# A change to a kernel

A Trainium2 kernel in raw Bass. Each change is traced through the code before it is run; then its result is given, and at the end why.

## The inputs

From the reference program:

~~~python
kernel_name = 'mk_conv_attn_hybrid_d4_conv_nchw512_r4_86b449'
~~~

The reference program's inputs, by name, type and shape:

~~~text
x: float32 [16, 128, 32, 32]
L0_conv_conv_w: float32 [128, 8, 3, 3]
L0_conv_bn1_gamma: float32 [128]
L0_conv_bn1_beta: float32 [128]
L0_conv_bn2_gamma: float32 [128]
L0_conv_bn2_beta: float32 [128]
L0_conv_prelu_a: float32 [128]
L1_conv_w_qkv: float32 [384, 128]
L1_conv_w_dw: float32 [384, 1, 5, 5]
L1_conv_w_pw: float32 [48, 8, 8]
L1_conv_w_proj: float32 [128, 256]
L1_conv_bn_gamma: float32 [128]
L1_conv_bn_beta: float32 [128]
L2_attn_wq_s: float32 [128, 128]
L2_attn_wk_s: float32 [128, 128]
L2_attn_wv_r: float32 [128, 32]
L2_attn_wq_r: float32 [128, 128]
L2_attn_wk_ret: float32 [16, 16]
L2_attn_w_out: float32 [128, 128]
L2_ffn_router_w: float32 [11, 128]
L2_ffn_W1: float32 [6, 128, 341]
L2_ffn_b1: float32 [6, 341]
L2_ffn_W2: float32 [6, 341, 128]
L2_ffn_b2: float32 [6, 128]
L3_attn_Wq: float32 [128, 4096]
L3_attn_bq: float32 [4096]
L3_attn_Wk: float32 [128, 1024]
L3_attn_bk: float32 [1024]
L3_attn_Wv: float32 [128, 1024]
L3_attn_bv: float32 [1024]
L3_attn_Wo: float32 [1024, 128]
L3_attn_bo: float32 [128]
L3_ffn_gate_w: float32 [1, 128, 8]
L3_ffn_experts: float32 [8, 128, 128]
~~~

## The kernel

This version passes the check below. Parts that the changes do not touch are left out, as marked.

~~~python
from contextlib import ExitStack
import concourse.bass as bass
from concourse import mybir
F32 = mybir.dt.float32
BF16 = mybir.dt.bfloat16
ALU = mybir.AluOpType
ACT = mybir.ActivationFunctionType
AX = mybir.AxisListType
C = 128
B = 16
HW = 32
N = HW * HW
T = B * N
CH = 512
NCH = T // CH
EPS = 1e-5
class Chain:
    def __init__(self, eng, sem, base=0):
        self.eng, self.sem, self.base, self.n = eng, sem, base, 0
    def __call__(self, ins):
        self.n += 1
        ins.then_inc(self.sem, 1)
        self.eng.wait_ge(self.sem, self.base + self.n)
class Mem:
# ... lines 25 to 33 left out
    def sb(self, name, shape, dt=F32):
        return self.ctx.enter_context(self.nc.sbuf_tensor(f"{self.tag}_{name}", shape, dt))
    def ps(self, name, shape, dt=F32):
        return self.ctx.enter_context(self.nc.psum_tensor(f"{self.tag}_{name}", shape, dt))
    def sem(self, name):
        self.sems.append(self.nc.alloc_semaphore(f"{self.tag}_{name}"))
        return self.sems[-1]
# ... lines 41 to 54 left out
        s = m.sem("step")
# ... lines 56 to 73 left out
def phase_conv(nc, K, D, X):
    P = HW + 2
    TAPS = 9
    CIN = 8
    NW = CIN * TAPS
    with Mem(nc, "conv") as m:
        Y = m.sb("Y", [C, T])
# ... lines 81 to 101 left out
        rg_ready, s1_ready, s2_ready, sw_ready = (m.sem(x) for x in ("rg_ready", "s1_ready", "s2_ready", "sw_ready"))
# ... lines 103 to 117 left out
            def _(sp):
                for q in range(4):
                    sp.dma_start(X[:, q * 4 * N:(q + 1) * 4 * N].rearrange("c (b n) -> c b n", n=N),
                                 D["x"][4 * q:4 * q + 4].rearrange("b c n -> c b n")).then_inc(x_in[q], 16)
                with sp.Fori(0, B) as b:
                    sp.wait_ge(acc_saved, 2 * b + 4)
                    sp.dma_start(D["conv"][:, bass.ds(b * N, N)], Y[:, bass.ds(b * N, N)]).then_inc(y_out, 16)
                sp.wait_ge(y_out, 16 * B)
# ... lines 126 to 295 left out
        for t, (py, px) in enumerate(PATTERN):
# ... lines 297 to 305 left out
def wait_if(eng, sem, value):
    if not isinstance(value, int) or value > 0:
        eng.wait_ge(sem, value)
# ... lines 309 to 322 left out
TAPS = 25
# ... lines 324 to 330 left out
def phase_linatt(nc, K, D, X):
    with Mem(nc, "la") as m:
# ... lines 333 to 368 left out
        w_in = m.sem("w_in")
# ... lines 370 to 406 left out
        with nc.Block() as block:
            @block.sync
            def _(sp):
                def residual(b):
                    for h in range(2):
                        wait_if(sp, x_final, 2 * b + h - 1)
                        sp.dma_start(res[h][:, :], D["conv"][:, bass.ds(b * N + h * CH, CH)]).then_inc(res_in[h], 16)
# ... lines 414 to 598 left out
            def _(v):
# ... lines 600 to 602 left out
                def sums(b):
                    for h in range(2):
                        v.wait_ge(linear, 2 * b + h + 1)
                        v.scalar_tensor_tensor(res[h][:, :], half(b, h), resid[:, bass.ds(b, 1)], res[h][:, :], ALU.mult, ALU.add)\
                         .then_inc(summed, 1)
                    for h in range(2):
                        v.wait_ge(summed, 4 * b + h + 1)
                        v.tensor_tensor(half(b, h), half(b, h), res[h][:, :], ALU.add).then_inc(summed, 1)
# ... lines 611 to 620 left out
                v.wait_ge(w_in, 80)
# ... lines 622 to 697 left out
            def _(a):
                def lines(b):
                    a.wait_ge(shift_ready, b + 1)
                    for h in range(2):
                        a.wait_ge(res_in[h], 16 * b + 16)
                        a.activation(res[h][:, :], res[h][:, :], ACT.Identity, bias=shift[:, :],
                                     scale=resid[:, 2 * B + 1:2 * B + 2]).then_inc(linear, 1)
                def negatives(b):
                    for h in range(2):
                        a.wait_ge(summed, 4 * b + h + 3)
                        a.activation(res[h][:, :], res[h][:, :], ACT.Relu, scale=-1.0).then_inc(negative, 1)
# ... lines 709 to 712 left out
                def project(b, u):
                    n = acc_project(b)
                    for c in range(6):
# ... lines 716 to 723 left out
                        a.copy(interior(u, p, 16 * h, 16), acc[(c + 2) % 4][:, :].rearrange("c (y x) -> c y x", x=HW)).then_inc(acc_saved, 1)
                def chunk(b, c, last):
# ... lines 726 to 730 left out
                    else:
                        if h == 0:
                            wait_if(a, tp_ready, tp_aggregate(b - 1, False) + 2 * part + 2 if not isinstance(b, int) or b else 0)
                        a.copy(agg[:, part, cols], acc[c][:, :]).then_inc(acc_saved, 1)
                def work(step, b, last):
                    if step[0] == "tp":
# ... lines 737 to 744 left out
                        else:
                            a.copy(vT[:, lo:hi, 0:C], tp[c % 2][:, 0:hi - lo, :]).then_inc(tp_saved, 1)
                    elif step[0] == "nr":
                        h = step[1]
                        a.wait_ge(rb_ready, 2 * b + h + 1)
                        for z in range(2):
                            wait_if(a, o_ready, 4 * b + 2 * h + z - 1)
                            a.copy(recs[z][:, :], rb[z][:, :]).then_inc(recs_ready, 1)
                    elif step[0] == "y":
# ... lines 754 to 757 left out
                        a.copy(y[h][:, :], yp[:, :]).then_inc(y_saved, 1)
# ... lines 759 to 778 left out
def phase_linatt_norm(nc, K, D, X):
    with Mem(nc, "lan") as m:
# ... lines 781 to 784 left out
        S, T0, V = (cv[:, i:i + 1] for i in range(3))
# ... lines 786 to 789 left out
        W = 2 * N
        NT = T // W
        with nc.Block() as block:
            @block.sync
            def _(sp):
                def load(k, u):
                    sp.dma_start(y[u][:, :], D["proj"][:, bass.ds(k * W, W)]).then_inc(y_in[u], 16)
                load(0, 0)
                load(1, 1)
                with sp.Fori(1, NT // 2) as i:
                    for u in range(2):
                        sp.wait_ge(sum_ready, 2 * i + u - 1)
                        load(2 * i + u, u)
            @block.gpsimd
            def _(g):
                for i, name in enumerate(("bn_gamma", "bn_beta")):
                    g.dma_start(par[:, i:i + 1], col(D["L1_conv_" + name])).then_inc(par_in, 16)
                g.wait_ge(var_ready, 1)
                step = Chain(g, pool)
                rsqrt_eps(g, step, K, S, mv[:, 1:2], EPS)
                g.sem_inc(s_ready, 1)
# ... lines 811 to 827 left out
            def _(a):
                a.wait_ge(coef_ready, 1)
                with a.Fori(0, NT // 2) as i:
                    for u in range(2):
                        a.wait_ge(y_in[u], 16 * i + 16)
                        a.activation(y[u][:, :], y[u][:, :], ACT.Identity, bias=T0, scale=S).then_inc(lin_ready, 1)
def over(eng, total, step, r=2, peel=1):
    for n in range(r * peel):
        step(n, n % r, False)
    with eng.Fori(peel, total // r - 1) as i:
        for u in range(r):
            step(r * i + u, u, False)
    for n in range(total - r, total):
        step(n, n % r, n == total - 1)
def ahead(n, r=2):
    return not isinstance(n, int) or n + r < NCH
class LayerNorm:
    def __init__(self, m, K, X, r=2):
        self.K, self.X, self.r = K, X, r
        self.xs = [m.sb(f"ln_xs{u}", [C, CH]) for u in range(r)]
        self.xt = [m.sb(f"ln_xt{u}", [C, 4, C]) for u in range(r)]
        self.st = [m.sb(f"ln_st{u}", [C, 4, 6]) for u in range(r)]
        self.mv = [m.sb(f"ln_mv{u}", [C, 4, 2]) for u in range(r)]
        self.ab = [m.sb(f"ln_ab{u}", [C, 2, 4]) for u in range(r)]
        self.front = [m.ps(f"ln_front{u}", [C, 4, C]) for u in range(r)]
        self.back = m.ps("ln_back", [C, CH])
        self.staged = [m.sem(f"ln_staged{u}") for u in range(r)]
        self.front_ready, self.stat, self.mv_ready, self.gp, self.ab_ready, self.xt_ready, self.back_ready, self.saved = (
            m.sem("ln_" + x) for x in ("front_ready", "stat", "mv_ready", "gp", "ab_ready", "xt_ready", "back_ready", "saved"))
    def sync(self, sp, n, u):
        wait_if(sp, self.front_ready, n - self.r + 1)
        sp.dma_start(self.xs[u][:, :], self.X[:, bass.ds(n * CH, CH)]).then_inc(self.staged[u], 16)
    def tensor_front(self, pe, n, u):
        pe.wait_ge(self.staged[u], (16 // self.r) * (n - u) + 16)
        wait_if(pe, self.xt_ready, n - self.r + 1)
        for r in range(4):
            last = pe.transpose(self.front[u][:, r, :], self.xs[u][:, r * C:(r + 1) * C], self.K["ident"][:, :])
        last.then_inc(self.front_ready, 1)
    def tensor_back(self, pe, n, u):
        pe.wait_ge(self.xt_ready, n + 1)
        wait_if(pe, self.saved, n)
        for r in range(4):
            last = pe.transpose(self.back[:, r * C:(r + 1) * C], self.xt[u][:, r, :], self.K["ident"][:, :])
# ... lines 871 to 882 stand in the diff
    def gpsimd(self, g, n, u):
        g.wait_ge(self.mv_ready, n + 1)
        wait_if(g, self.xt_ready, n - self.r + 1)
        rstd, shift = self.ab[u][:, 0, :], self.ab[u][:, 1, :]
        g.tensor_tensor(rstd, self.mv[u][:, :, 1], self.K["eps"][:, :], ALU.add).then_inc(self.gp, 1)
        g.wait_ge(self.gp, 3 * n + 1)
        g.tensor_tensor(rstd, rstd, self.K["neghalf"][:, 0:4], ALU.pow).then_inc(self.gp, 1)
        g.wait_ge(self.gp, 3 * n + 2)
        g.tensor_tensor(shift, self.mv[u][:, :, 0], rstd, ALU.mult).then_inc(self.gp, 1)
        g.wait_ge(self.gp, 3 * n + 3)
        g.tensor_tensor(shift, shift, self.K["negone"][:, :], ALU.mult).then_inc(self.ab_ready, 1)
    def scalar(self, a, n, u, used=None):
        a.wait_ge(self.ab_ready, n + 1)
        wait_if(a, self.back_ready, n - self.r + 1)
        if used is not None:
            used(n, u)
        for r in range(4):
            last = a.activation(self.xt[u][:, r, :], self.front[u][:, r, :], ACT.Identity,
                                bias=self.ab[u][:, 1, r:r + 1], scale=self.ab[u][:, 0, r:r + 1])
        last.then_inc(self.xt_ready, 1)
    def vector_save(self, v, n, out):
        v.wait_ge(self.back_ready, n + 1)
        v.tensor_copy(out, self.back[:, :]).then_inc(self.saved, 1)
SH = 8
DH = 16
RH = 2
# ... lines 909 to 914 left out
def phase_attn_prep(nc, K, D, X):
    R = 4
    with Mem(nc, "ap") as m:
        ln = LayerNorm(m, K, X)
# ... lines 919 to 929 left out
        w_in, pool, m_ready, w_ready, wu_mm = (m.sem(x) for x in ("w_in", "pool", "m_ready", "w_ready", "wu_mm"))
# ... lines 931 to 935 left out
        with nc.Block() as block:
            @block.sync
            def _(sp):
                for dst, src in ((wq, "wq_s"), (wk, "wk_s"), (wqr, "wq_rT"), (wkr, "wk_retT")):
                    sp.dma_start(dst[:, :], D[src]).then_inc(w_in, 16)
                sp.dma_start(wuv[:, C:C + RVW], D["wv_r"]).then_inc(w_in, 16)
# ... lines 942 to 948 left out
                for w in range(R):
                    sp.wait_ge(z_out[w], 16 * NCH // R)
                    sp.wait_ge(u_out[w], 16 * NCH // R)
# ... lines 952 to 962 left out
                def step(n, w, last):
                    ln.gpsimd(g, n, w % 2)
                    if not isinstance(n, int) or n > 1:
                        lows(n - 2, (w - 2) % R)
# ... lines 967 to 970 left out
            def _(pe):
# ... lines 972 to 974 left out
                pe.wait_ge(w_in, 80)
                def step(n, u, last):
# ... lines 977 to 979 left out
                    pe.wait_ge(ln.saved, n + 1)
# ... lines 981 to 993 left out
            def _(v):
                step = Chain(v, vec)
                v.wait_ge(w_in, 80)
# ... lines 997 to 1001 left out
                def step(n, w, last):
                    u = w % 2
                    wait_if(v, uv_ready, 2 * n - 2)
                    ln.vector_save(v, n, xc[u][:, :])
                    if not isinstance(n, int) or n > 0:
                        results(n - 1, (w - 1) % R)
                    if ahead(n):
                        ln.vector_stats(v, n + 2, u)
# ... lines 1010 to 1024 left out
            def _(a):
                def step(n, w, last):
# ... lines 1027 to 1032 left out
                    for z in range(2):
                        a.wait_ge(z_ready, 2 * n + z + 1)
                        wait_if(a, z_out[w], 16 // R * (n - w))
                        a.activation(part[w][:, z, 0, :], pz[z][:, :], ACT.Copy, scale=SCALE if z == 0 else 1.0).then_inc(high, 1)
                def mids(n, w):
                    for z in range(2):
                        a.wait_ge(left1, 2 * n + z + 1)
                        a.copy(part[w][:, z, 1, :], left[w][z][:, :]).then_inc(mid, 1)
# ... lines 1041 to 1093 left out
def phase_attn(nc, K, D, X):
# ... lines 1095 to 1099 left out
    with Mem(nc, "at") as m:
# ... lines 1101 to 1104 left out
        sums = m.sb("sums", [C, 4, CH])
# ... lines 1106 to 1118 left out
        S = [m.ps(f"S{u}", [C, CH]) for u in range(RING)]
        num = m.ps("num", [C, CH])
        den = m.ps("den", [C, CH])
        w_in, const_ready = m.sem("w_in"), m.sem("const_ready")
# ... lines 1123 to 1132 left out
        post_step, sim_ready, e_ready, esum_ready, rsum_ready, out_ready = (
            m.sem(x) for x in ("post_step", "sim_ready", "e_ready", "esum_ready", "rsum_ready", "out_ready"))
# ... lines 1135 to 1140 left out
        def side_at(b, what, last=False):
# ... lines 1142 to 1153 left out
        def side_free(b, at):
# ... lines 1155 to 1158 left out
            before = SIDE0 if is_first(b) else SIDE3 if tail else SIDE1 if isinstance(b, int) and b == 1 else SIDE2
# ... lines 1160 to 1164 left out
        with nc.Block() as block:
# ... lines 1166 to 1217 left out
            def _(g):
# ... lines 1219 to 1225 left out
                def retrieve(b, h, part, tokens):
# ... lines 1227 to 1230 left out
                    pv = prod[:, :, :].rearrange("p i (s r d) -> p (i s) r d", r=RH, d=DH)
# ... lines 1232 to 1367 left out
            def _(v):
                def drain(w, b, u, at, bank):
# ... lines 1370 to 1430 left out
            def _(a):
# ... lines 1432 to 1450 left out
                def softmax2(job):
# ... lines 1452 to 1455 left out
                    a.activation(sim[:, :, :], sim[:, :, :], ACT.Exp, scale=-SCALE).then_inc(e_ready, 1)
                def slot(b, u, last):
# ... lines 1458 to 1460 left out
                    for k in range(STEPS):
                        saved = None
                        if k % 8 < 2 and (k >= 8 or not first):
                            saved = (b, k // 8 - 1, k % 8) if k >= 8 else (b - 1, 3, k % 8)
# ... lines 1465 to 1476 left out
def phase_norm(nc, K, X, Y, tag, tokens=None, sums=None, early=None):
    with Mem(nc, tag) as m:
        R = 4
        ln = LayerNorm(m, K, X, R)
        tok_out = [m.sem(f"tok_out{u}") for u in range(R)]
        with nc.Block() as block:
            @block.sync
            def _(sp):
                over(sp, NCH, lambda n, u, last: ln.sync(sp, n, u), R)
            @block.gpsimd
            def _(g):
                over(g, NCH, lambda n, u, last: ln.gpsimd(g, n, u), R)
            @block.scalar
            def _(a):
                def step(n, u, last):
# ... lines 1492 to 1494 left out
                    wait_if(a, tok_out[u], 16 // R * (n - u))
                    ln.scalar(a, n, u)
                    a.wait_ge(ln.xt_ready, n + 1)
                    a.dma_start(tokens[bass.ds(n * CH, CH), :].rearrange("(r p) c -> p r c", p=C), ln.xt[u][:, :, :])\
                     .then_inc(tok_out[u], 16)
# ... lines 1500 to 1502 left out
                if tokens is not None:
                    for u in range(R):
                        a.wait_ge(tok_out[u], 16 * NCH // R)
            @block.tensor
            def _(pe):
                def step(n, u, last):
                    ln.tensor_back(pe, n, u)
                    if ahead(n, R):
                        ln.tensor_front(pe, n + R, u)
                for n in range(R):
                    ln.tensor_front(pe, n, n)
                over(pe, NCH, step, R)
            @block.vector
            def _(v):
                def step(n, u, last):
                    if sums is None:
                        ln.vector_save(v, n, Y[:, bass.ds(n * CH, CH)])
                    else:
                        v.wait_ge(ln.back_ready, n + 1)
                        v.tensor_scalar(Y[:, bass.ds(n * CH, CH)], ln.back[:, :], 1.0, None, ALU.mult, ALU.add,
                                        accum_out=sums[:, bass.ds(n, 1)]).then_inc(ln.saved, 1)
# ... lines 1524 to 1541 left out
def phase_router(nc, K, D, sums, wcol, b2w):
    with Mem(nc, "rt") as m:
# ... lines 1544 to 1560 left out
        w_in, vec, pe_s, act, rev_ready = (m.sem(x) for x in ("w_in", "vec", "pe", "act", "rev_ready"))
        mean_ready, max_ready, wt_ready, w11_ready, ew_ready = (
            m.sem(x) for x in ("mean_ready", "max_ready", "wt_ready", "w11_ready", "ew_ready"))
        NM, SUM, V1, V2, R1, S = (cv[:, i:i + 1] for i in range(6))
        with nc.Block() as block:
            @block.sync
            def _(sp):
                for dst, src in ((rw, "router_wT"), (pwx, "pwx"), (pw6, "pw6"), (b2, "ffn_b2")):
                    sp.dma_start(dst[:, :], D[src]).then_inc(w_in, 16)
            @block.gpsimd
            def _(g):
                g.iota(rev[:, :], pattern=[[-1, NP11]], base=NP11, channel_multiplier=0,
                       allow_small_or_imprecise_dtypes=True).then_inc(rev_ready, 1)
            @block.tensor
            def _(pe):
                pe.wait_ge(w_in, 64)
# ... lines 1577 to 1579 left out
                pe.transpose(pt[:, :], t1[:, :], K["ident"][0:B, 0:B]).then_inc(pe_s, 1)
# ... lines 1581 to 1587 left out
            def _(a):
                a.wait_ge(max_ready, 1)
                a.activation(p[:, :], pl[:, :], ACT.Exp, bias=NM, accum_out=SUM).then_inc(act, 1)
# ... lines 1591 to 1627 left out
def phase_ffn(nc, K, D, X, Y, wcol, b2w):
    R = 4
    LEAD = 2
    with Mem(nc, "ff") as m:
# ... lines 1632 to 1638 left out
        w_in, w2_ready, h_mm, h_ready, h_used, o_mm, x_ready = (
            m.sem(x) for x in ("w_in", "w2_ready", "h_mm", "h_ready", "h_used", "o_mm", "x_ready"))
        ITEMS = 2 * FT
        with nc.Block() as block:
            @block.sync
            def _(sp):
                sp.dma_start(w1[:, :, :], D["W1"]).then_inc(w_in, 16)
                sp.dma_start(w2[:, :, :], D["W2"]).then_inc(w_in, 16)
                sp.dma_start(b1[:, :], D["b1"]).then_inc(w_in, 16)
            @block.tensor
            def _(pe):
                pe.wait_ge(w_in, 48)
# ... lines 1651 to 1655 left out
                def batch(b, u, last):
                    pe.wait_ge(w2_ready, b + 1)
                    for j in range(ITEMS):
# ... lines 1659 to 1663 left out
                        if f == 0:
                            wait_if(pe, x_ready, 2 * b + half - 1)
# ... lines 1666 to 1672 left out
            def _(a):
                a.wait_ge(w_in, 48)
# ... lines 1675 to 1682 left out
            def _(v):
                v.wait_ge(w_in, 48)
                def scale(b, u):
                    wait_if(v, h_used, ITEMS * (b - 1))
                    v.tensor_tensor(w2s[u][:, :, :], w2[:, :, :],
                                    wcol[:, :, bass.ds(b, 1)].to_broadcast([C, FT, C]), ALU.mult).then_inc(w2_ready, 1)
                def batch(b, u, last):
                    for half in range(2):
                        v.wait_ge(h_used, ITEMS * b + FT * (half + 1))
                        xb = X[:, bass.ds(b * N + half * CH, CH)]
                        v.scalar_tensor_tensor(xb, po[half][:, :], b2w[:, bass.ds(b, 1)], xb, ALU.add, ALU.add)\
                         .then_inc(x_ready, 1)
                        if half == 0 and not last:
                            scale(b + 1, 1 - u)
                scale(0, 0)
                over_batches(v, batch)
G8 = 8
H4 = 4
def gqa_weights(m):
    W = {"wk": m.sb("wk", [C, G8, C]), "wqT": m.sb("wqT", [C, G8 * H4, C]), "wvT": m.sb("wvT", [C, G8, C]),
         "wo": m.sb("wo", [C, G8, C]), "bkT": m.sb("bkT", [C, G8]), "bvT": m.sb("bvT", [C, G8]),
         "bqT": m.sb("bqT", [C, G8 * H4]), "bo": m.sb("bo", [C, 1])}
    return W, m.sem("w_in")
def gqa_load(eng, D, W, w_in):
    for dst, src in (("wk", "Wk"), ("wqT", "WqT"), ("wvT", "WvT"), ("wo", "Wo")):
# ... lines 1708 to 1714 stand in the diff
        wk, wqT, wvT, wo = (W[x] for x in ("wk", "wqT", "wvT", "wo"))
        bkT, bvT, bqT, bo = (W[x] for x in ("bkT", "bvT", "bqT", "bo"))
        xsum = m.sb("xsum", [C, B])
        ksum = m.sb("ksum", [C, G8, B])
        bk_ = m.sb("bqk", [C, GH, B])
        sw = m.sb("sw", [C, B, GH])
        sb_ = m.sb("sbias", [C, B, GH])
# ... lines 1722 to 1754 stand in the diff
                pe.wait_ge(xs_ready, 1)
                for g in range(G8):
                    last = pe.matmul(pc[:, g * B:(g + 1) * B], wk[:, g, :], xsum[:, :], start=True, stop=True)
                last.then_inc(k_mm, 1)
# ... lines 1759 to 1805 stand in the diff
                v.wait_ge(w_in, 128)
                step0(v.reduce_sum(xsum[:, :], sums[:, :].rearrange("c (b h) -> c b h", h=2), AX.X))
                v.sem_inc(xs_ready, 1)
                step0(v.tensor_scalar(bkT[:, :], bkT[:, :], float(N), None, ALU.mult))
                v.wait_ge(k_mm, 1)
                step0(v.tensor_tensor(ksum[:, :, :], pc[:, 0:G8 * B].rearrange("p (g b) -> p g b", b=B),
                                      bkT[:, :].rearrange("p (g o) -> p g o", o=1).to_broadcast([C, G8, B]), ALU.add))
                v.sem_inc(ks_ready, 1)
                for g in range(G8):
                    last = v.tensor_tensor(bk_[:, g * H4:(g + 1) * H4, :],
                                           ksum[:, g:g + 1, :].to_broadcast([C, H4, B]),
                                           bqT[:, g * H4:(g + 1) * H4].rearrange("p (g o) -> p g o", o=1).to_broadcast([C, H4, B]), ALU.mult)
                step0(last)
                v.sem_inc(ks_ready, 1)
                step0(v.memset(base[:, 0:C], 0.0))
                step0(v.tensor_copy(base[:, C:C + 1], bo[:, :]))
# ... lines 1822 to 1852 stand in the diff
                                                  ALU.mult, ALU.add))
                    v.sem_inc(a_ready, 1)
                def residual(b, u):
                    for h in range(2):
                        v.wait_ge(o_mm, 2 * b + h + 1)
# ... lines 1858 to 1878 stand in the diff
NT = T // C
CLIP = 1e-10
def phase_route(nc, K, D, Y, ids, places, ws):
    with Mem(nc, "sk") as m:
        gw = m.sb("gw", [C, 32])
        gT = [m.sb(f"gT{u}", [C, CH]) for u in range(2)]
        G = m.sb("G", [C, NT, E8])
        GE = m.sb("GE", [C, E8, NT])
        tmp = m.sb("tmp", [C, NT, E8])
        tmpE = m.sb("tmpE", [C, E8, NT])
# ... lines 1889 to 1898 left out
        earlier = m.sb("earlier", [C, C])
# ... lines 1900 to 1908 left out
        need, need_here, first, end = (m.sb(x, [C, 1]) for x in ("need", "need_here", "first", "end"))
# ... lines 1910 to 1949 left out
        with nc.Block() as block:
            @block.sync
            def _(sp):
                sp.wait_ge(const_ready, 1)
                sp.dma_start(gw[:, 0:E8], D["gate_w"]).then_inc(g_in, 16)
                sp.wait_ge(const_ready, 2)
                for k in range(NT // 16):
                    sp.dma_start(D["res"].rearrange("(p t) c -> p t c", p=C)[:, 16 * k:16 * k + 16, :],
                                 zeros[:, :, :]).then_inc(zero_out, 16)
                sp.wait_ge(zero_out, 16 * (NT // 16))
# ... lines 1960 to 1974 left out
            def _(pe):
                pe.wait_ge(g_in, 16)
                def step(n, u, last):
                    wait_if(pe, g_copied, n - 1)
                    for j in range(4):
                        done = pe.matmul(pp[u][32 * j:32 * j + 32, :], gw[:, :],
                                         Y[:, bass.ds((4 * n + j) * CH, CH)], start=True, stop=True)
                    done.then_inc(g_mm, 1)
                    if not isinstance(n, int) or n:
                        tokens(n - 1, 1 - u)
                def tokens(n, u):
# ... lines 1986 to 1993 left out
                for i in range(ITERS):
                    pe.wait_ge(part_ready, i + 1)
                    pe.matmul(pr, K["ones"][:, :], part[:, :], start=True, stop=True).then_inc(sum_mm, 1)
# ... lines 1997 to 2030 left out
            def _(a):
                def step(n, u, last):
                    a.wait_ge(g_mm, n + 1)
                    wait_if(a, g_tp, n - 1)
                    a.copy(gT[u][:, :], pp[u]).then_inc(g_copied, 1)
                over(a, NG4, step)
                a.wait_ge(cgT_ready, 2)
                a.copy(cgL[:, CH:N], cgT[:, 1, :]).then_inc(cgL_ready, 1)
                a.wait_ge(chosen_ready, 1)
                a.copy(chosen_b[:, :], chosen[:, :]).then_inc(chosen_copied, 1)
                a.wait_ge(rank_ready, 1)
                a.copy(rank_b[:, :], rank[:, :]).then_inc(rank_copied, 1)
            @block.vector
            def _(v):
                step = Chain(v, vec)
                step(v.reduce_sum(emask[:, :], K["ident"][:, :].rearrange("p (s e) -> p e s", e=E8), AX.X))
                v.tensor_copy(same_e[:, :].rearrange("p (s e) -> p s e", e=E8),
                              emask[:, :].rearrange("p (o e) -> p o e", o=1).to_broadcast([C, 16, E8])).then_inc(masks_ready, 1)
# ... lines 2049 to 2144 left out
def phase_experts(nc, K, D, X, ids, places, ws):
    TI = N // C
    with Mem(nc, "ex") as m:
# ... lines 2148 to 2159 left out
        x_mm, x_ready = m.sem("x_mm"), m.sem("x_ready")
        with nc.Block() as block:
# ... lines 2162 to 2173 left out
            def _(sp):
                sp.dma_start(ew[:, :, :], D["experts"]).then_inc(e_in, 16)
                sp.wait_ge(added, 16 * E8)
                def step(b, u, last):
                    wait_if(sp, x_mm, 2 * b - 6)
                    sp.dma_start(rows[u][:, :, :], D["res"].rearrange("(p t) c -> p t c", p=C)[:, bass.ds(b * TI, TI), :])\
                      .then_inc(rows_in[u], 16)
                over(sp, B, step, 4)
            @block.tensor
            def _(pe):
                for e in range(E8):
                    pe.wait_ge(got_in, 16 * E8)
                    wait_if(pe, t_saved, e - 1)
                    pe.transpose(pt[e % 2][:, :], got[:, e, :], K["ident"][:, :]).then_inc(t_ready, 1)
# ... lines 2188 to 2192 left out
                def step(b, u, last):
                    pe.wait_ge(rows_in[u], 4 * (b - u) + 16)
                    for h in range(2):
                        wait_if(pe, x_ready, 2 * b + h - 3)
                        for r in range(4):
                            done = pe.transpose(px[u % 2][h][:, r, :], rows[u][:, 4 * h + r, :], K["ident"][:, :])
                        done.then_inc(x_mm, 1)
                over(pe, B, step, 4)
            @block.vector
            def _(v):
# ... lines 2203 to 2208 left out
                def step(b, u, last):
                    for h in range(2):
                        v.wait_ge(x_mm, 2 * b + h + 1)
                        xb = X[:, bass.ds(b * N + h * CH, CH)]
                        v.tensor_tensor(xb, xb, px[u][h][:, :, :].rearrange("p r c -> p (r c)"), ALU.add).then_inc(x_ready, 1)
                over(v, B, step)
            @block.scalar
            def _(a):
                def step(b, u, last):
                    a.wait_ge(x_ready, 2 * b + 2)
                    a.dma_start(D["out"][bass.ds(b, 1)].rearrange("o c n -> c (o n)"), X[:, bass.ds(b * N, N)]).then_inc(out[u], 16)
                over(a, B, step)
                for u in range(2):
                    a.wait_ge(out[u], 16 * B // 2)
def build(nc, D):
    with ExitStack() as ctx:
        def sb(name, shape, dt=F32):
            return ctx.enter_context(nc.sbuf_tensor(name, shape, dt))
        K = {"ident": sb("ident", [C, C]), "ones": sb("ones", [C, C]),
             "neghalf": sb("neghalf", [C, C]), "mask8": sb("mask8", [C, C]),
             "eps": sb("eps", [C, 4]), "negone": sb("negone", [C, 4]),
             "stats": sb("bnstats", [C, NCH, 6]), "resid": sb("resid", [C, 2 * B + 2])}
        X = sb("X", [C, T])
        D["conv"] = nc.dram_tensor("conv", [C, T], F32).ap()
        D["proj"] = nc.dram_tensor("proj", [C, T], F32).ap()
        D["qk"] = nc.dram_tensor("qk", [2, 3, C, T], BF16).ap()
        D["tokens"] = nc.dram_tensor("tokens", [T, C], F32).ap()
        D["res"] = nc.dram_tensor("res", [T, C], F32).ap()
        D["u"] = nc.dram_tensor("u", [C, T // C, C + RVW], F32).ap()
        phase_constants(nc, K)
        phase_conv(nc, K, D, X)
        phase_linatt(nc, K, D, X)
        phase_linatt_norm(nc, K, D, X)
        phase_attn_prep(nc, K, D, X)
        phase_attn(nc, K, D, X)
        with Mem(nc, "ffn") as m:
            Y = m.sb("Y", [C, T])
            wcol, b2w = m.sb("wcol", [C, FT, B]), m.sb("b2w", [C, B])
            sums = m.sb("sums", [C, NCH])
# ... lines 2248 to 2264 stand in the diff
    import numpy as np
    x = {k: np.asarray(v) for k, v in inputs.items()}
    w = x["L0_conv_conv_w"]
    out = {"x": x["x"].reshape(B, C, N),
           "conv_w": w.reshape(C, 72),
           "conv_wt": np.tile(w.reshape(C, 8, 9).transpose(1, 2, 0), (16, 1, 1))}
    for k in ("bn1_gamma", "bn1_beta", "bn2_gamma", "bn2_beta", "prelu_a"):
        out["L0_conv_" + k] = x["L0_conv_" + k]
    out["w_qkvT"] = x["L1_conv_w_qkv"].reshape(16, 3, 8, C).transpose(3, 1, 0, 2).reshape(C, 3, C)
    w = x["L1_conv_w_proj"].reshape(C, 2, C).transpose(2, 1, 0)
# ... lines 2275 to 2282 left out
    out["wq_rT"] = x["L2_attn_wq_r"].T
    out["wk_retT"] = np.tile(x["L2_attn_wk_ret"].T, (8, 8))
    out["router_wT"] = x["L2_ffn_router_w"].T
# ... lines 2286 to 2290 left out
    out["b1"] = np.pad(x["L2_ffn_b1"].reshape(-1), (0, pad)).reshape(FT, C).T
    out["W2"] = np.pad(x["L2_ffn_W2"].reshape(E6 * F, C), ((0, pad), (0, 0))).reshape(FT, C, C).transpose(1, 0, 2)
    out["Wk"] = x["L3_attn_Wk"].reshape(C, G8, C)
# ... lines 2294 to 2308 left out
    arrays, D = {}, {}
    for name, a in data.items():
        arrays[f"in_{name}_dram"] = a
        D[name] = nc.dram_tensor(f"in_{name}_dram", a.shape, mybir.dt.from_np(a.dtype), kind="ExternalInput").ap()
# ... lines 2313 to 2316 left out
~~~

## The check

Each version is built for the chip and then run in the instruction-level simulator with its race detector on. The run must end, and the outputs must be finite and agree with the reference within bounds. A version can fail by a data race, a semaphore race, a deadlock, NaN or inf, wrong values, a read of memory that it has not written, or a refusal by the build. The simulator fills memory that was never written with NaN and refuses most reads of bytes that still belong to an earlier tile. The race detector takes semaphore waits and drains, with what follows from them, as order. Queue order serves between TensorE's matmuls and transposes, except in the row-tile case below; on another engine it does not order a compute instruction's write after an earlier compute instruction's read, whatever the distance. It also counts as data races, when nothing orders them, two engines on one PSUM bank and 32-partition quadrant, reads included; two matmuls from different row tiles of one tiling mode into one bank and quadrant; and two Pool instructions in which different Q7 cores both read or both write the same 16 partitions, the cores being counted from each operand's start partition. A wait on an engine's compute instruction covers its earlier compute instructions. Most reads of SBUF or PSUM bytes last written under another tensor's name are refused, padding included.

## Change 1, to the kernel above

~~~diff
--- before.py
+++ after.py
@@ -871,12 +871,12 @@
         last.then_inc(self.back_ready, 1)
     def vector_stats(self, v, n, u):
         v.wait_ge(self.front_ready, n + 1)
+        wait_if(v, self.ab_ready, n - self.r + 1)
         for r in range(4):
             last = v.bn_stats(self.st[u][:, r, :], self.front[u][:, r, :])
         last.then_inc(self.stat, 1)
         v.wait_ge(self.stat, 1)
         v.wait_ge(self.stat, n + 1)
-        wait_if(v, self.ab_ready, n - self.r + 1)
         for r in range(4):
             last = v.bn_aggr(self.mv[u][:, r, :], self.st[u][:, r, :])
         last.then_inc(self.mv_ready, 1)
@@ -1708,7 +1708,7 @@
         eng.dma_start(W[dst][:, :, :], D[src]).then_inc(w_in, 16)
     for name in ("bkT", "bvT", "bqT", "bo"):
         eng.dma_start(W[name][:, :], D[name]).then_inc(w_in, 16)
-def phase_gqa(nc, K, D, X, Y, W, w_in, sums):
+def phase_gqa_norm(nc, K, D, X, Y, W, w_in, sums, tokens):
     GH = G8 * H4
     TL = N // C
     with Mem(nc, "gq") as m:
@@ -1722,33 +1722,74 @@
         vo = m.sb("vo", [C, G8, C + 1])
         base = m.sb("base", [C, C + 1])
         ys = [m.sb(f"ys{u}", [C, N]) for u in range(2)]
-        sc = m.sb("sc", [C, TL, GH])
+        sc = [m.sb(f"sc{u}", [C, TL, GH]) for u in range(2)]
         red = m.sb("red", [C, TL * H4])
         wsum = m.sb("wsum", [C, G8])
         A = [m.sb(f"A{u}", [C, C + 1]) for u in range(2)]
         top = m.sb("top", [C, TL * H4])
-        pa = m.ps("pa", [C, CH])
+        ln = LayerNorm(m, K, X, 2)
+        pa, pv = ln.back, ln.front
         pc = m.ps("pc", [C, CH])
-        pv = [m.ps(f"pv{h}", [C, 4, C]) for h in range(2)]
-        psc = m.ps("psc", [C, TL, GH])
-        pws = m.ps("pws", [C, TL, GH])
+        back = [ln.back, pc]
+        tok_out = [m.sem("tok_out0"), m.sem("tok_out1")]
+        psc = [m.ps(f"psc{u}", [C, TL, GH]) for u in range(2)]
         po = [m.ps(f"po{h}", [C, CH]) for h in range(2)]
         vec, xs_ready, ks_ready = (m.sem(x) for x in ("vec", "xs_ready", "ks_ready"))
         k_mm, vo_mm, sw_mm, sb_mm, bvo_mm = (m.sem(x) for x in ("k_mm", "vo_mm", "sw_mm", "sb_mm", "bvo_mm"))
-        sw_ready, sb_ready = m.sem("sw_ready"), m.sem("sb_ready")
+        sw_ready, sb_ready, wsum_ready = m.sem("sw_ready"), m.sem("sb_ready"), m.sem("wsum_ready")
         y_in = [m.sem("y_in0"), m.sem("y_in1")]
         s_mm, sub_ready, e_ready, w_ready, ws_mm, a_ready, o_mm, x_ready, dstep = (
             m.sem(x) for x in ("s_mm", "below_max", "e_ready", "w_ready", "ws_mm", "a_ready", "o_mm", "x_ready", "dstep"))
-        NW = 3 + 1 + G8
+        NW = 3 + G8
         def y_count(b, u):
             return (b // 2 + 1) * 16 if isinstance(b, int) else 8 * b + (16 - 8 * u)
+        def among(n):
+            return not isinstance(n, int) or 0 <= n < NCH
+        def pipeline(eng, step, drain):
+            for s in range(4):
+                step(s, s % 2, False)
+            with eng.Fori(2, B // 2 - 2) as i:
+                for u in range(2):
+                    step(2 * i + u, u, False)
+            for s in range(B - 4, B + drain):
+                step(s, s % 2, s >= B - 1)
+        def before(b, end):
+            return not isinstance(b, int) or b < end
         with nc.Block() as block:
             @block.sync
             def _(sp):
-                def step(b, u, last):
+                def images(b, u):
                     wait_if(sp, s_mm, b - 1)
                     sp.dma_start(ys[u][:, :], Y[:, bass.ds(b * N, N)]).then_inc(y_in[u], 16)
-                over(sp, B, step)
+                def chunk_in(n, u):
+                    if isinstance(n, int) and n < 2:
+                        sp.wait_ge(x_ready, n + 1)
+                    else:
+                        sp.wait_ge(ln.mv_ready, n - 1)
+                    sp.dma_start(ln.xs[u][:, :], X[:, bass.ds(n * CH, CH)]).then_inc(ln.staged[u], 16)
+                def chunk_out(n, u):
+                    sp.wait_ge(ln.xt_ready, n + 1)
+                    sp.dma_start(tokens[bass.ds(n * CH, CH), :].rearrange("(r p) c -> p r c", p=C), ln.xt[u][:, :, :])\
+                      .then_inc(tok_out[u], 16)
+                def step(s, u, last):
+                    if before(s + 3, B):
+                        images(s + 3, 1 - u)
+                    if among(2 * s - 2):
+                        chunk_in(2 * s - 2, 0)
+                    if among(2 * s - 5):
+                        chunk_out(2 * s - 5, 1)
+                    if among(2 * s - 1):
+                        chunk_in(2 * s - 1, 1)
+                    if among(2 * s - 4):
+                        chunk_out(2 * s - 4, 0)
+                for b in range(3):
+                    images(b, b % 2)
+                pipeline(sp, step, 3)
+                for u in range(2):
+                    sp.wait_ge(tok_out[u], 16 * NCH // 2)
+            @block.gpsimd
+            def _(g):
+                over(g, NCH, lambda n, u, last: ln.gpsimd(g, n, u))
             @block.tensor
             def _(pe):
                 pe.wait_ge(w_in, 128)
@@ -1759,47 +1800,79 @@
                 for g in range(G8):
                     last = pe.matmul(pv[g // 4][:, g % 4, :], wvT[:, g, :], wo[:, g, :], start=True, stop=True)
                 last.then_inc(vo_mm, 1)
+                for g in range(G8):
+                    last = pe.matmul(psc[1][:, 0, g:g + 1], wo[:, g, :], bvT[:, g:g + 1], start=True, stop=True)
+                last.then_inc(bvo_mm, 1)
                 pe.wait_ge(ks_ready, 1)
                 for i in range(GH):
                     last = pe.matmul(pa[:, i * B:(i + 1) * B], wqT[:, i, :], ksum[:, i // H4, :], start=True, stop=True)
                 last.then_inc(sw_mm, 1)
                 pe.wait_ge(ks_ready, 2)
                 pe.matmul(pc[:, :], K["ones"][:, :], bk_[:, :, :].rearrange("p i b -> p (i b)"), start=True, stop=True).then_inc(sb_mm, 1)
-                for g in range(G8):
-                    last = pe.matmul(pws[:, 0, g:g + 1], wo[:, g, :], bvT[:, g:g + 1], start=True, stop=True)
-                last.then_inc(bvo_mm, 1)
                 pe.wait_ge(sw_ready, 1)
                 pe.wait_ge(sb_ready, 1)
                 def scores(b, u):
                     pe.wait_ge(y_in[u], y_count(b, u))
-                    wait_if(pe, sub_ready, b)
-                    pe.matmul(psc[:, :, :], K["ident"][:, :], sb_[:, bass.ds(b, 1), :].to_broadcast([C, TL, GH]),
+                    wait_if(pe, wsum_ready, b - 1)
+                    pe.matmul(psc[u][:, :, :], K["ident"][:, :], sb_[:, bass.ds(b, 1), :].to_broadcast([C, TL, GH]),
                               start=True, stop=False)
                     for t in range(TL):
-                        last = pe.matmul(psc[:, t, :], ys[u][:, t * C:(t + 1) * C], sw[:, bass.ds(b, 1), :].rearrange("p o g -> p (o g)"),
+                        last = pe.matmul(psc[u][:, t, :], ys[u][:, t * C:(t + 1) * C], sw[:, bass.ds(b, 1), :].rearrange("p o g -> p (o g)"),
                                          start=False, stop=(t == TL - 1))
                     last.then_inc(s_mm, 1)
-                def sums(b):
+                def sums(b, u):
                     pe.wait_ge(w_ready, b + 1)
-                    pe.matmul(pws[:, :, :], K["ones"][:, :], sc[:, :, :], start=True, stop=True).then_inc(ws_mm, 1)
+                    pe.matmul(psc[u][:, :, :], K["ones"][:, :], sc[u][:, :, :], start=True, stop=True).then_inc(ws_mm, 1)
                 scores(0, 0)
-                sums(0)
                 scores(1, 1)
-                def step(b, u, last):
-                    if not isinstance(b, int) or b + 2 < B:
-                        scores(b + 2, u)
+                sums(0, 0)
+                def outputs(b, u):
                     pe.wait_ge(a_ready, b + 1)
                     for h in range(2):
                         wait_if(pe, x_ready, 2 * b - 1 + h)
                         pe.matmul(po[h][:, :], A[u][:, 0:C], Y[:, bass.ds(b * N + h * CH, CH)], start=True, stop=True).then_inc(o_mm, 1)
-                    if not last:
-                        sums(b + 1)
-                over(pe, B, step)
+                def channels(n, u):
+                    pe.wait_ge(ln.xt_ready, n + 1)
+                    wait_if(pe, ln.saved, n - 1)
+                    for r in range(4):
+                        last = pe.transpose(back[u][:, r * C:(r + 1) * C], ln.xt[u][:, r, :], K["ident"][:, :])
+                    last.then_inc(ln.back_ready, 1)
+                def step(s, u, last):
+                    if among(2 * s - 4):
+                        ln.tensor_front(pe, 2 * s - 4, 0)
+                    if among(2 * s - 6):
+                        channels(2 * s - 6, 0)
+                    if before(s + 2, B):
+                        scores(s + 2, u)
+                    if before(s, B):
+                        outputs(s, u)
+                    if among(2 * s - 3):
+                        ln.tensor_front(pe, 2 * s - 3, 1)
+                    if among(2 * s - 5):
+                        channels(2 * s - 5, 1)
+                    if before(s + 1, B) and not last:
+                        sums(s + 1, 1 - u)
+                pipeline(pe, step, 3)
             @block.scalar
             def _(a):
-                with a.Fori(0, B) as b:
+                def powers(b, u):
                     a.wait_ge(sub_ready, b + 1)
-                    a.activation(sc[:, :, :], sc[:, :, :], ACT.Exp, scale=C ** -0.5).then_inc(e_ready, 1)
+                    a.activation(sc[u][:, :, :], sc[u][:, :, :], ACT.Exp, scale=C ** -0.5).then_inc(e_ready, 1)
+                def normal(n, u, save_n):
+                    if among(save_n):
+                        a.wait_ge(ln.back_ready, save_n + 1)
+                    if among(n):
+                        wait_if(a, tok_out[u], 8 * (n - u))
+                        ln.scalar(a, n, u)
+                    if among(save_n):
+                        a.copy(Y[:, bass.ds(save_n * CH, CH)], back[u][:, :]).then_inc(ln.saved, 1)
+                def step(s, u, last):
+                    if before(s + 1, B) and not last:
+                        powers(s + 1, 1 - u)
+                    normal(2 * s - 5, 1, 2 * s - 7)
+                    normal(2 * s - 4, 0, 2 * s - 6)
+                powers(0, 0)
+                pipeline(a, step, 4)
             @block.vector
             def _(v):
                 step0 = Chain(v, vec)
@@ -1822,31 +1895,32 @@
                 v.wait_ge(vo_mm, 1)
                 for h in range(2):
                     step0(v.tensor_copy(vo[:, 4 * h:4 * h + 4, 0:C], pv[h][:, :, :]))
+                v.wait_ge(bvo_mm, 1)
+                step0(v.tensor_copy(vo[:, :, C], psc[1][:, 0, 0:G8]))
                 for dst, src, mm, ready in ((sw, pa, sw_mm, sw_ready), (sb_, pc, sb_mm, sb_ready)):
                     v.wait_ge(mm, 1)
                     for h in range(H4):
                         step0(v.tensor_copy(dst[:, :, h * G8:(h + 1) * G8],
                                             src[:, :].rearrange("p (g h b) -> p h b g", h=H4, b=B)[:, h, :, :]))
                     v.sem_inc(ready, 1)
-                v.wait_ge(bvo_mm, 1)
-                step0(v.tensor_copy(vo[:, :, C], pws[:, 0, 0:G8]))
-                scv = sc[:, :, :].rearrange("p t (h g) -> p (t h) g", g=G8)
-                pscv = psc[:, :, :].rearrange("p t (h g) -> p (t h) g", g=G8)
-                def below_max(b, st):
+                scv = [x[:, :, :].rearrange("p t (h g) -> p (t h) g", g=G8) for x in sc]
+                pscv = [x[:, :, :].rearrange("p t (h g) -> p (t h) g", g=G8) for x in psc]
+                def below_max(b, u, st):
                     v.wait_ge(s_mm, b + 1)
-                    st(v.reduce_max(top[:, :], pscv, AX.X))
-                    wait_if(v, ws_mm, b)
-                    v.tensor_tensor(scv, pscv, top[:, :].rearrange("p (t o) -> p t o", o=1).to_broadcast([C, TL * H4, G8]),
+                    st(v.reduce_max(top[:, :], pscv[u], AX.X))
+                    wait_if(v, ws_mm, b - 1)
+                    v.tensor_tensor(scv[u], pscv[u], top[:, :].rearrange("p (t o) -> p t o", o=1).to_broadcast([C, TL * H4, G8]),
                                     ALU.subtract).then_inc(sub_ready, 1)
-                def weights(b, st):
+                def weights(b, u, st):
                     v.wait_ge(e_ready, b + 1)
-                    st(v.reduce_sum(red[:, :], scv, AX.X))
+                    st(v.reduce_sum(red[:, :], scv[u], AX.X))
                     st(v.reciprocal(red[:, :], red[:, :]))
-                    v.tensor_tensor(scv, scv, red[:, :].rearrange("p (t o) -> p t o", o=1).to_broadcast([C, TL * H4, G8]),
+                    v.tensor_tensor(scv[u], scv[u], red[:, :].rearrange("p (t o) -> p t o", o=1).to_broadcast([C, TL * H4, G8]),
                                     ALU.mult).then_inc(w_ready, 1)
                 def mixing(b, u, st):
                     v.wait_ge(ws_mm, b + 1)
-                    st(v.reduce_sum(wsum[:, :], pws[:, :, :].rearrange("p t (h g) -> p g (t h)", g=G8), AX.X))
+                    v.reduce_sum(wsum[:, :], psc[u][:, :, :].rearrange("p t (h g) -> p g (t h)", g=G8), AX.X).then_inc(wsum_ready, 1)
+                    v.wait_ge(wsum_ready, b + 1)
                     wait_if(v, o_mm, 2 * b - 2)
                     for g in range(G8):
                         st(v.scalar_tensor_tensor(A[u][:, :], vo[:, g, :], wsum[:, g:g + 1], A[u][:, :] if g else base[:, :],
@@ -1858,21 +1932,27 @@
                         xb = X[:, bass.ds(b * N + h * CH, CH)]
                         v.scalar_tensor_tensor(xb, po[h][:, :], A[u][:, C:C + 1], xb, ALU.add, ALU.add).then_inc(x_ready, 1)
                 st = Chain(v, dstep)
-                below_max(0, st)
-                weights(0, st)
+                below_max(0, 0, st)
+                weights(0, 0, st)
                 FIRST = st.n
-                def step(b, u, last):
-                    st = Chain(v, dstep, NW * b + FIRST)
-                    if not last:
-                        below_max(b + 1, st)
-                    if not isinstance(b, int) or b:
-                        residual(b - 1, 1 - u)
-                    mixing(b, u, st)
-                    if not last:
-                        weights(b + 1, st)
+                def step(s, u, last):
+                    if not isinstance(s, int) or s:
+                        residual(s - 1, 1 - u)
+                    st = Chain(v, dstep, NW * s + FIRST)
+                    if before(s + 1, B):
+                        below_max(s + 1, 1 - u, st)
+                    if before(s, B):
+                        mixing(s, u, st)
+                    if among(2 * s - 4):
+                        ln.vector_stats(v, 2 * s - 4, 0)
+                    if before(s + 1, B):
+                        weights(s + 1, 1 - u, st)
                         assert st.n == NW
-                over(v, B, step)
-                residual(B - 1, 1)
+                    if among(2 * s - 3):
+                        ln.vector_stats(v, 2 * s - 3, 1)
+                pipeline(v, step, 1)
+                for n in range(NCH - 2, NCH):
+                    ln.vector_stats(v, n, n % 2)
 E8 = 8
 ITERS = 8
 TOP = N // E8
@@ -2248,17 +2328,15 @@
             phase_norm(nc, K, X, Y, "n2", sums=sums)
             phase_router(nc, K, D, sums, wcol, b2w)
             phase_ffn(nc, K, D, X, Y, wcol, b2w)
-        with Mem(nc, "gqa") as m:
+        with Mem(nc, "late") as m:
             Y = m.sb("Y", [C, T])
-            sums = m.sb("sums", [C, NCH])
-            W, w_in = gqa_weights(m)
-            phase_norm(nc, K, X, Y, "n3", sums=sums, early=lambda a: gqa_load(a, D, W, w_in))
-            phase_gqa(nc, K, D, X, Y, W, w_in, sums)
-        with Mem(nc, "moe") as m:
-            Y = m.sb("Y", [C, T])
+            with Mem(nc, "gqa") as mg:
+                sums = mg.sb("sums", [C, NCH])
+                W, w_in = gqa_weights(mg)
+                phase_norm(nc, K, X, Y, "n3", sums=sums, early=lambda a: gqa_load(a, D, W, w_in))
+                phase_gqa_norm(nc, K, D, X, Y, W, w_in, sums, D["tokens"])
             ids, places = (m.sb(x, [C, E8], mybir.dt.int32) for x in ("ids", "places"))
             ws = m.sb("ws", [C, E8])
-            phase_norm(nc, K, X, Y, "n4", D["tokens"])
             phase_route(nc, K, D, Y, ids, places, ws)
             phase_experts(nc, K, D, X, ids, places, ws)
 def layout(inputs):
~~~

### Trace

1. Hunks in order.
   - `vector_stats`: the wait on `ab_ready` moves ahead of `bn_stats`.
   - `phase_gqa` becomes `phase_gqa_norm` with `tokens`.
   - Allocations: two `sc`, two `psc`, no `pws`, a `LayerNorm` with r=2; `pa, pv` alias `ln.back, ln.front`; `back = [ln.back, pc]`; `tok_out`, `wsum_ready`; `NW = 3 + G8`; helpers `among`, `pipeline`, `before`.
   - Sync gets image loads plus chunk loads and stores. Pool runs `ln.gpsimd`.
   - Tensor: the bvT product moves to `psc[1]`, and steps mix fronts, channels, scores, outputs and sums.
   - Scalar: exps, normalisation, saves into Y. Vector: reordered step with stats.
   - `build`: one Y in `late`, with `gqa` nested and the n4 norm gone.

2. Space. PSUM holds ln.back 1, front 2, pc 1, psc 2, po 2: eight banks, which fits exactly. `psc` is 8*32*4 = 1024 bytes. Could the two share a bank? The passing version left `mixing(b-1)` reading `pws` unordered against `scores(b+1)` writing `psc`. The two went through the same kind of allocation, and a shared bank would have failed there, so small tensors get separate banks. SBUF: X and Y 128 KiB, constants about 3, weights about 28, phase buffers about 23, ln about 9. That is near 191 KiB against roughly 208.

3. Setup aliases. `front` holds the vo products, read by `step0(v.tensor_copy(vo...` ; `psc[1]` holds bvo, read after `bvo_mm`; `pa` and `pc` are read in the sw/sb loop. All these copies are chained before the `sw_ready` and `sb_ready` increments. PE waits on both before any score or transpose, so every reuse is behind its readers, and the reads use the names that were written.

4. Loop coverage. `pipeline` gives s=0..3, Fori i=2..5 (s=4..11), then s=12 to B+drain-1.
   - PE drain 3, up to 18: fronts 30, 31 at s=17; channels 30, 31 at s=18.
   - ACT drain 4, up to 19: chunk 30 at s=17, chunk 31 at s=18, save 31 at s=19.
   - DVE up to 16: stats 28, 29, then 30, 31 from the tail loop.
   - SP up to 18: loads 30, 31 at s=16; stores 30 at s=17 and 31 at s=18.
   - Scores reach 15 at s=13; sums and powers reach 15 at s=14, where `last` is False.
   - Final `tok_out` is 16 stores * 16 = 256, matching `16 * NCH // 2`. Inside Fori the smallest index is 2*4-7=1, so assuming `among` true for expressions is sound.

5. Does `chunk_in` read finished X? Chunks 0 and 1 wait for `x_ready` 1 and 2. Chunk 2 waits for `mv_ready` 1, and stats(0) runs in DVE step 2 after `residual(1)`, which wrote chunks 2 and 3. In general stats(2s-4) and stats(2s-3) follow residual(s-1), which wrote 2s-2 and 2s-1. A wait on an engine's compute instruction covers its earlier compute instructions. The last case, chunk 30, waits on stats(28) in step 16 after residual(15). The xs slot is free as well, since stats(n-2) waited for `front_ready`.

6. psc and sc slots. `scores(b)` waits `wsum_ready` >= b-1, so the reduce of mixing(b-2) on the same slot is over. `sums(b,u)` overwrites the scores after `w_ready` b+1, which follows both DVE reads through sub and exp. DVE then reads after `ws_mm`. `below_max(b)` waits `ws_mm` >= b-1, so sums(b-2) has read `sc[u]`. The ident matmul with start=True covers all 256 columns before the accumulating ones, so interleaved use of the bank loses no partial sum.

7. Same-engine DVE hazards, as queue order does not order a write after a read.
   - `top` at b: the subtract of b-1 finished before ACT's exp, whose `e_ready` weights(b-1) awaited.
   - `red`: mixing(s) awaited `ws_mm` s+1, which follows w_ready s+1, before weights(s+1).
   - `wsum`: its eight readers are chained.
   - `A[u]` at mixing(s): o_mm 2s, awaited in residual(s-1), implies x_ready 2s-2, hence residual(s-2) has read column C.
   - `st[u]`: the moved wait gives `ab_ready` n-1, which follows bn_aggr(n-2), and the same wait protects `mv[u]`.
   - Chain counts: below_max 1, mixing 8, weights 2 = 11 = NW; FIRST = 3.

8. Does the moved wait hang the other users? In attn_prep `vector_save(n)` precedes `vector_stats(n+2)`; it needs back_ready n+1, which implies ab_ready n+1, the awaited value. The n2 and n3 save steps also wait for back_ready n+1. Their call of `vector_stats` is among the left-out lines; the tensor side runs R=4 ahead, and with that lead the awaited value is again n+1.

9. Deadlock in the merged step s.
   - DVE residual(s-1), below_max(s+1) and mixing(s) need only PE step s-1 (outputs, scores, sums).
   - PE front(2s-4) needs chunk_in from SP step s-1 and xt of 2s-6 from ACT step s-1; channels(2s-6) needs save 2s-8, ACT step s-1. Then scores(s+2) needs mixing(s) and images(s+2), which opens SP step s-1.
   - ACT powers(s+1) needs below_max(s+1); normal(2s-5) needs stats of DVE step s-1, channels(2s-7) of PE step s-1, and store 2s-7 of SP step s-1.
   - PE front(2s-3) and channels(2s-5) need xt 2s-5 and save 2s-7, both in that first ACT part. DVE stats(2s-3) follows.
   - ACT normal(2s-4) needs stats(2s-4), placed before weights, and channels(2s-6), placed before scores. SP then runs on stats and xt of step s.
   No edge points forward. At s=2 and 3, absent items only remove edges.

10. Layer-norm buffers. `xt[u]`: `back_ready` n-1 and `tok_out[u]` >= 8*(n-u); n=2 gives 16, n=3 gives 16. `front[u]` rewrite waits xt_ready n-1, after both DVE and ACT reads. `back[u]`: channels(n) waits saved >= n-1, meaning chunk n-2. DVE and ACT reads of one front bank are separated by mv_ready and ab_ready, so the bank-collision rule of the Trainium skill's PSUM page holds. `staged` gives 16k+16 for chunk 2k+u.

11. Y is now overwritten in place. The save of chunk n waits back_ready n+1, reached through xt, stats, front, staged and x_ready from the output matmul that read Y chunk n. The image DMA ended before PE passed `y_in`. Images later in Y are disjoint. phase_route then reads `late_Y`, all 32 chunks written.

12. DMA semaphores: each new load or store on a slot is issued only after its predecessor's count was awaited (staged by PE, then mv; tok_out by ACT, then xt), so no wait mixes two transfers. GpSimd touches only SBUF.

13. Forecast: a pass. The riskiest new access is the ACT copy into Y while that Y still feeds images and outputs, closed by `a.wait_ge(ln.back_ready, save_n + 1)`. Next is the indirect X ordering through `ln.mv_ready`, closed by residual standing first in the DVE step. What remains uncertain is the left-out code of `Mem` and the expression limits of the builder.

Verdict before the run: it passes the check (chance of passing: 85 in 100).

### Result

The version passed the check. It also gave the right result on a Trainium2 chip.

## Why change 1 passed

A near version failed with a data race:

~~~text
PsumBankConflict: PSUM bank conflict (core 0): DVE READ(gq_psc) and the earlier PE WRITE(gq_psc) both use PSUM bank 4, partitions 0-31, and nothing orders them: the earlier instruction is PE instruction #14226 and engine DVE is only synchronized with PE instructions through #14217.
Prior Instruction I-23290 :  PE Matmult out=[dt.float32@gq_psc_set+480:[[512, 128], [1, 32]]] in=[dt.float32@gq_sw_set+32:[[512, 128], [1, 32]], dt.float32@gq_ys1_set+896:[[1024, 128], [1, 128]]] start_tensor_calc=False stop_tensor_calc=True tile_size=(128, 128) tile_position=(0, 0)  update:S[gq_s_mm]++1
[cut]
~~~

From that version to this one (the hunks that bear on the fault; 2 others are left out):

~~~diff
--- before.py
+++ after.py
@@ -1733,14 +1733,13 @@
         back = [ln.back, pc]
         tok_out = [m.sem("tok_out0"), m.sem("tok_out1")]
-        psc = m.ps("psc", [C, 2, TL, GH])
-        pws = m.ps("pws", [C, TL, GH])
+        psc = [m.ps(f"psc{u}", [C, TL, GH]) for u in range(2)]
         po = [m.ps(f"po{h}", [C, CH]) for h in range(2)]
         vec, xs_ready, ks_ready = (m.sem(x) for x in ("vec", "xs_ready", "ks_ready"))
         k_mm, vo_mm, sw_mm, sb_mm, bvo_mm = (m.sem(x) for x in ("k_mm", "vo_mm", "sw_mm", "sb_mm", "bvo_mm"))
-        sw_ready, sb_ready = m.sem("sw_ready"), m.sem("sb_ready")
+        sw_ready, sb_ready, wsum_ready = m.sem("sw_ready"), m.sem("sb_ready"), m.sem("wsum_ready")
         y_in = [m.sem("y_in0"), m.sem("y_in1")]
         s_mm, sub_ready, e_ready, w_ready, ws_mm, a_ready, o_mm, x_ready, dstep = (
             m.sem(x) for x in ("s_mm", "below_max", "e_ready", "w_ready", "ws_mm", "a_ready", "o_mm", "x_ready", "dstep"))
-        NW = 3 + 1 + G8
+        NW = 3 + G8
         def y_count(b, u):
             return (b // 2 + 1) * 16 if isinstance(b, int) else 8 * b + (16 - 8 * u)
@@ -1802,4 +1801,7 @@
                     last = pe.matmul(pv[g // 4][:, g % 4, :], wvT[:, g, :], wo[:, g, :], start=True, stop=True)
                 last.then_inc(vo_mm, 1)
+                for g in range(G8):
+                    last = pe.matmul(psc[1][:, 0, g:g + 1], wo[:, g, :], bvT[:, g:g + 1], start=True, stop=True)
+                last.then_inc(bvo_mm, 1)
                 pe.wait_ge(ks_ready, 1)
                 for i in range(GH):
@@ -1808,21 +1810,18 @@
                 pe.wait_ge(ks_ready, 2)
                 pe.matmul(pc[:, :], K["ones"][:, :], bk_[:, :, :].rearrange("p i b -> p (i b)"), start=True, stop=True).then_inc(sb_mm, 1)
-                for g in range(G8):
-                    last = pe.matmul(pws[:, 0, g:g + 1], wo[:, g, :], bvT[:, g:g + 1], start=True, stop=True)
-                last.then_inc(bvo_mm, 1)
                 pe.wait_ge(sw_ready, 1)
                 pe.wait_ge(sb_ready, 1)
                 def scores(b, u):
                     pe.wait_ge(y_in[u], y_count(b, u))
-                    wait_if(pe, sub_ready, b - 1)
-                    pe.matmul(psc[:, u, :, :], K["ident"][:, :], sb_[:, bass.ds(b, 1), :].to_broadcast([C, TL, GH]),
+                    wait_if(pe, wsum_ready, b - 1)
+                    pe.matmul(psc[u][:, :, :], K["ident"][:, :], sb_[:, bass.ds(b, 1), :].to_broadcast([C, TL, GH]),
                               start=True, stop=False)
                     for t in range(TL):
-                        last = pe.matmul(psc[:, u, t, :], ys[u][:, t * C:(t + 1) * C], sw[:, bass.ds(b, 1), :].rearrange("p o g -> p (o g)"),
+                        last = pe.matmul(psc[u][:, t, :], ys[u][:, t * C:(t + 1) * C], sw[:, bass.ds(b, 1), :].rearrange("p o g -> p (o g)"),
                                          start=False, stop=(t == TL - 1))
                     last.then_inc(s_mm, 1)
                 def sums(b, u):
                     pe.wait_ge(w_ready, b + 1)
-                    pe.matmul(pws[:, :, :], K["ones"][:, :], sc[u][:, :, :], start=True, stop=True).then_inc(ws_mm, 1)
+                    pe.matmul(psc[u][:, :, :], K["ones"][:, :], sc[u][:, :, :], start=True, stop=True).then_inc(ws_mm, 1)
                 scores(0, 0)
                 scores(1, 1)
@@ -1897,4 +1896,6 @@
                 for h in range(2):
                     step0(v.tensor_copy(vo[:, 4 * h:4 * h + 4, 0:C], pv[h][:, :, :]))
+                v.wait_ge(bvo_mm, 1)
+                step0(v.tensor_copy(vo[:, :, C], psc[1][:, 0, 0:G8]))
                 for dst, src, mm, ready in ((sw, pa, sw_mm, sw_ready), (sb_, pc, sb_mm, sb_ready)):
                     v.wait_ge(mm, 1)
@@ -1903,8 +1904,6 @@
                                             src[:, :].rearrange("p (g h b) -> p h b g", h=H4, b=B)[:, h, :, :]))
                     v.sem_inc(ready, 1)
-                v.wait_ge(bvo_mm, 1)
-                step0(v.tensor_copy(vo[:, :, C], pws[:, 0, 0:G8]))
                 scv = [x[:, :, :].rearrange("p t (h g) -> p (t h) g", g=G8) for x in sc]
-                pscv = [psc[:, u, :, :].rearrange("p t (h g) -> p (t h) g", g=G8) for u in range(2)]
+                pscv = [x[:, :, :].rearrange("p t (h g) -> p (t h) g", g=G8) for x in psc]
                 def below_max(b, u, st):
                     v.wait_ge(s_mm, b + 1)
@@ -1921,5 +1920,6 @@
                 def mixing(b, u, st):
                     v.wait_ge(ws_mm, b + 1)
-                    st(v.reduce_sum(wsum[:, :], pws[:, :, :].rearrange("p t (h g) -> p g (t h)", g=G8), AX.X))
+                    v.reduce_sum(wsum[:, :], psc[u][:, :, :].rearrange("p t (h g) -> p g (t h)", g=G8), AX.X).then_inc(wsum_ready, 1)
+                    v.wait_ge(wsum_ready, b + 1)
                     wait_if(v, o_mm, 2 * b - 2)
                     for g in range(G8):
~~~

The rule comes from the check's text and the skill's PSUM page: two engines on one PSUM bank and 32-partition quadrant must be ordered, even at different columns.

The near version held both score slots in `psc = m.ps("psc", [C, 2, TL, GH])`. That is 2*8*32*4 = 2048 bytes, exactly one bank. The PE write at `gq_psc_set+480` is 256+224, so slot 1, t=7. With `gq_sw_set+32` (image 1) it is the last matmul of `scores(1, 1)`. DVE was synchronized through #14217, nine matmuls before #14226, and `scores` issues 1+8 = 9. So DVE had waited only for `scores(0, 0)`. The unnamed reader is likely the `reduce_max` of `below_max(0)` on slot 0.

Here `psc = [m.ps(f"psc{u}", [C, TL, GH]) for u in range(2)]` gives each slot its own bank. The near version already used eight banks, so `pws` had to go. The bias product moved to `psc[1]`, read before `sw_ready`. The sums now overwrite `psc[u]` after `w_ready`.

A slot therefore stays in use until the reduce in `mixing`. `wait_if(pe, wsum_ready, b - 1)` makes `scores(b)` wait for the reduce of `mixing(b-2)` on the same slot. The old `sub_ready` wait would not have covered that read (not run).

The trace in hindsight. Steps 2 and 6 decided it: separate banks, eight in all, then slot reuse closed by `wsum_ready`, `w_ready` and `ws_mm`. NW = 1+8+2 = 11, FIRST = 3, `tok_out` ends at 256, and the last chunk is saved at s=19.

Step 2 inferred one bank per small tensor from the passing version's unordered `pws` read and `psc` write, as the allocator is not printed; the clean run supports it. Step 8 rested on the left-out caller of `vector_stats` in the r=4 norm and in part on left-out prep lines; the pass settles that no hang arises there. Step 13 ranked the copy into `Y` as riskiest, while the near run shows the score banks were the place that broke. Its doubts about `Mem` and the builder are settled for this version.

To carry over. When a PSUM scratch tensor is doubled so that one engine fills a slot while another reads the other, check in bytes that the slots fall in different banks, and that each refill waits for the last reader of its slot, including any result later folded into it.
